# A change to a kernel

A Trainium2 kernel in Tile for eight cores. Each change is traced through the code before it is run; then its result is given, and at the end why.

## The inputs

From the reference program:

~~~python
kernel_name = 'mk_seq_postln_d1_jaxref_r4_2bd950'
~~~

The reference program's inputs, by name, type and shape, before any split over the cores:

~~~text
L0_attn_x: bfloat16 [2, 2048, 256]
L0_attn_time_decay: bfloat16 [256]
L0_attn_time_first: bfloat16 [256]
L0_attn_time_mix_k: bfloat16 [1, 1, 256]
L0_attn_time_mix_v: bfloat16 [1, 1, 256]
L0_attn_time_mix_r: bfloat16 [1, 1, 256]
L0_attn_Wk: bfloat16 [256, 256]
L0_attn_Wv: bfloat16 [256, 256]
L0_attn_Wr: bfloat16 [256, 256]
L0_attn_Wo: bfloat16 [256, 256]
L0_ffn_W1: bfloat16 [8, 256, 1024]
L0_ffn_b1: bfloat16 [8, 1024]
L0_ffn_W2: bfloat16 [8, 1024, 256]
L0_ffn_b2: bfloat16 [8, 256]
L0_ffn_Wg: bfloat16 [256, 8]
L0_ffn_bg: bfloat16 [8]
~~~

## The kernel

This version passes the check below.

~~~python
import numpy as np
import concourse.bass as bass
from concourse import mybir
from concourse.kernels.custom_comms.operand import get_peer_info
from concourse.libnrt import ArmIdentity
BF = mybir.dt.bfloat16
FP = mybir.dt.float32
HF = mybir.dt.float16
I32 = mybir.dt.int32
U32 = mybir.dt.uint32
ALU = mybir.AluOpType
ACT = mybir.ActivationFunctionType
ENG = mybir.EngineType
X = mybir.AxisListType.X
P = 128
T = 512
NT = 4
C = 256
E = 8
F = 1024
NEG = -1.0e30
FLOOR = -1.0e20
WARM = 7
ORDER = [0, 2, 4, 6, 1, 3, 5, 7]
def input_shard_spec():
    return {}
def _rank_table():
    tab = np.zeros((8, 32), np.float32)
    for r in range(8):
        b, q = divmod(r, 4)
        tab[r, 0] = 0.0 if q == 0 else 1.0
        for s in range(8):
            bs, qs = divmod(s, 4)
            if bs == b and qs < q:
                tab[r, 1 + s] = 512.0 * (q - 1 - qs)
                tab[r, 9 + s] = 0.0
            else:
                tab[r, 1 + s] = 0.0
                tab[r, 9 + s] = NEG
    return tab
def _to_rank0(arm):
    by_logical = {ArmIdentity(k, n=128).logical: ArmIdentity(k, n=128).pa for k in range(128)}
    rank = arm.logical % 8
    return rank, get_peer_info(arm.pa, by_logical[arm.logical - rank])
def kernel(tc, ins, outs):
    nc = tc.nc
    out = outs[0][:, :, :].flatten_outer_dims()
    x = ins["L0_attn_x"][:, :, :].flatten_outer_dims()
    tab = nc.inline_tensor(_rank_table(), name="rank_table")
    with (
        tc.sbuf_pool(name="const", bufs=1) as cp,
        tc.sbuf_pool(name="rot", bufs=2) as rp,
        tc.psum_pool(name="ps", bufs=2) as pp,
        tc.manual_schedule(),
    ):
        _body(tc, nc, ins, out, x, tab, cp, rp, pp)
def _body(tc, nc, ins, out, x, tab, cp, rp, pp):
    V, S, G, PE, Q = nc.vector, nc.scalar, nc.gpsimd, nc.tensor, nc.sync
    groups = [list(range(8))]
    def bank(tag, shape, dt=FP, bufs=2):
        return pp.tile(shape, dt, tag=tag, bufs=bufs, name="bank_" + tag)
    def sb(name, shape, dt=FP, tag=None):
        return cp.tile(shape, dt, name=name, tag=tag or name)
    xs = sb("xs", [P, NT, C], BF)
    prow = sb("prow", [6, P], BF)
    prow2 = sb("prow2", [6, P], BF)
    rt = sb("rt", [P, 32])
    wsb = {n: sb("w" + n, [P, 2, C], BF) for n in ("Wk", "Wv", "Wr", "Wo")}
    pid = Q.partition_id()
    S.preload_act_table_set("exp_and_others")
    for n in ("k", "v", "r", "o"):
        S.dma_start(wsb["W" + n][:], ins["L0_attn_W" + n][:, :].rearrange("(o p) c -> p o c", p=P))
    idf = sb("idf", [P, P])
    G.memset(idf[:], 0.0)
    G.affine_select(out=idf[:], in_=idf[:], compare_op=ALU.not_equal, fill=1.0, base=0, pattern=[[-1, P]], channel_multiplier=1)
    for j, n in enumerate(("k", "v", "r")):
        G.dma_start(prow[2 * j : 2 * j + 2, :], ins["L0_attn_time_mix_" + n][:, :, :].flatten().rearrange("(o p) -> o p", p=P))
    G.dma_start(prow2[0:2, :], ins["L0_attn_time_decay"][:].rearrange("(o p) -> o p", p=P))
    G.dma_start(prow2[2:4, :], ins["L0_attn_time_first"][:].rearrange("(o p) -> o p", p=P))
    Q.dma_start(xs[:], x[bass.ds(pid * T, T), :].rearrange("(i p) c -> p i c", p=P))
    Q.dma_start(prow2[4:6, :], x[bass.ds((pid * T + 4095) % 4096, 1), :].rearrange("a (o p) -> (a o) p", p=P))
    Q.dma_start(rt[:], tab[bass.ds(pid, 1), :].partition_broadcast(P))
    wg = sb("wg", [P, 2, E], BF)
    Q.dma_start(wg[:], ins["L0_ffn_Wg"][:, :].rearrange("(o p) e -> p o e", p=P))
    bgr = sb("bgr", [1, E], BF)
    Q.dma_start(bgr[:], ins["L0_ffn_bg"][:].unsqueeze(0))
    brow = sb("brow", [80, P], BF)
    Q.dma_start(brow[0:64, :], ins["L0_ffn_b1"][:, :].rearrange("e (f p) -> (e f) p", p=P))
    Q.dma_start(brow[64:80, :], ins["L0_ffn_b2"][:, :].rearrange("e (f p) -> (e f) p", p=P))
    w1, w2 = {}, {}
    for e in ORDER:
        w1[e] = sb(f"w1_{e}", [P, 2, F], BF)
        w2[e] = sb(f"w2_{e}", [P, 8, C], BF)
    def load_expert(e):
        Q.dma_start(w1[e][:], ins["L0_ffn_W1"][e, :, :].rearrange("(o p) f -> p o f", p=P))
        Q.dma_start(w2[e][:], ins["L0_ffn_W2"][e, :, :].rearrange("(o p) d -> p o d", p=P))
    load_expert(ORDER[0])
    load_expert(ORDER[1])
    wz = sb("wz", [P, T], BF)
    V.memset(wz[:], 0.0)
    idb = sb("idb", [P, P], BF)
    V.tensor_copy(idb[:], idf[:])
    nidb = sb("nidb", [P, P], BF)
    V.tensor_scalar_mul(nidb[:], idf[:], -1.0)
    ones = sb("ones", [P, P], BF)
    V.memset(ones[:], 1.0)
    eps = sb("eps", [P, 1])
    V.memset(eps[:], 1.0e-5)
    iot = sb("iot", [P, 1024], HF)
    G.iota(iot[:], pattern=[[1, 1024]], base=1, channel_multiplier=0, allow_small_or_imprecise_dtypes=True)
    utri = sb("utri", [P, P], BF)
    G.memset(utri[:], 1.0)
    G.affine_select(out=utri[:], in_=utri[:], compare_op=ALU.is_gt, fill=0.0, base=0, pattern=[[1, P]], channel_multiplier=-1)
    tokid = sb("tokid", [P, NT])
    G.iota(tokid[:], pattern=[[128, NT]], base=1, channel_multiplier=1, allow_small_or_imprecise_dtypes=True)
    iota8 = sb("iota8", [P, E])
    G.iota(iota8[:], pattern=[[1, E]], base=0, channel_multiplier=0, allow_small_or_imprecise_dtypes=True)
    every = [sb(f"every{i}", [P, 7, C], BF) for i in range(NT)]
    xr = sb("xr", [P, 2, C + E], BF)
    zr = sb("zr", [P, 2, C + E], BF)
    G.memset(xr[:], 0.0)
    for ct in range(2):
        G.tensor_copy(xr[:, ct, ct * P : (ct + 1) * P], idb[:])
    G.tensor_copy(xr[:, :, C : C + E], wg[:])
    sta = sb("sta", [48, P])
    str_ = sb("str_", [6, P])
    cc = tc.collective(replica_groups=groups, shared_outs=[sta[:]], sems=1)
    c1 = cc.__enter__()
    warm = bank("k", [P, T])
    for _ in range(WARM):
        PE.matmul(warm[:], lhsT=wz[:, 0:P], rhs=wz[:], start=True, stop=True)
    wA, wB, wps = {}, {}, {}
    def w_transpose(n, tag):
        wps[n] = [bank(tag, [P, C], BF) for ct in range(2)]
        for ct in range(2):
            for dt in range(2):
                PE.transpose(wps[n][ct][:, dt * P : (dt + 1) * P], wsb[n][:, dt, ct * P : (ct + 1) * P], idb[:])
        if n != "Wo":
            wA[n] = sb("wA" + n, [P, 2, C], BF)
            wB[n] = sb("wB" + n, [P, 2, C], BF)
    par = sb("par", [P, 6])
    om = sb("om", [P, 6])
    def w_mix(n, dve=(1,)):
        j = "kvr".index(n[1])
        for ct in range(2):
            m = 2 * j + ct
            for w, f in ((wA[n], par), (wB[n], om)):
                if ct in dve:
                    V.tensor_scalar_mul(w[:, ct, :], wps[n][ct][:], f[:, m : m + 1])
                else:
                    S.activation(w[:, ct, :], wps[n][ct][:], ACT.Copy, scale=f[:, m : m + 1])
    w_transpose("Wk", "m")
    pt = bank("a", [P, 6], BF)
    PE.transpose(pt[:], prow[:], idb[0:6, 0:6])
    V.tensor_copy(par[:], pt[:])
    V.tensor_scalar(om[:], par[:], -1.0, 1.0, ALU.mult, ALU.add)
    w_mix("Wk")
    xT = sb("xT", [P, 2, T + 2], BF)
    xps = []
    for ct in range(2):
        ps = bank("e", [P, T], BF)
        for i in range(NT):
            PE.transpose(ps[:, i * P : (i + 1) * P], xs[:, i, ct * P : (ct + 1) * P], idb[:])
        xps.append(ps)
    V.tensor_copy(xT[:, 0, 1 : T + 1], xps[0][:])
    S.copy(xT[:, 1, 1 : T + 1], xps[1][:])
    pt2 = bank("a", [P, 6], BF)
    PE.transpose(pt2[:], prow2[:], idb[0:6, 0:6])
    par2 = sb("par2", [P, 6])
    V.tensor_copy(par2[:], pt2[:])
    V.tensor_scalar_mul(xT[:, :, 0], par2[:, 4:6], rt[:, 0:1])
    wdec = sb("wdec", [P, 2])
    S.activation(wdec[:], par2[:, 0:2], ACT.Exp)
    V.tensor_scalar_mul(wdec[:], wdec[:], -1.0)
    wend = sb("wend", [P, 2])
    V.tensor_scalar_mul(wend[:], wdec[:], float(T))
    ramp = [sb(f"ramp{ct}", [P, T], tag=f"ramp{ct}") for ct in range(2)]
    S.activation(ramp[0][:], iot[:, 0:T], ACT.Copy, scale=wdec[:, 0:1])
    w_transpose("Wv", "m")
    w_mix("Wv")
    S.activation(ramp[1][:], iot[:, 0:T], ACT.Copy, scale=wdec[:, 1:2])
    u = par2[:, 2:4]
    ucl = sb("ucl", [P, 2])
    V.tensor_scalar(ucl[:], u, -1.0, 40.0, ALU.mult, ALU.add)
    cw = sb("cw", [P, 2, E])
    oo = sb("oo", [P, 2, E + 1])
    V.memset(oo[:, :, E : E + 1], FLOOR)
    for ct in range(2):
        V.scalar_tensor_tensor(cw[:, ct, :], rt[:, 1:9], wdec[:, ct : ct + 1], rt[:, 9:17], ALU.mult, ALU.add)
    def project(n, dt, tag, stop=True):
        ps = bank(tag, [P, T])
        ds = slice(dt * P, (dt + 1) * P)
        for ct in range(2):
            PE.matmul(ps[:], lhsT=wA[n][:, ct, ds], rhs=xT[:, ct, 1 : T + 1], start=ct == 0, stop=False)
            PE.matmul(ps[:], lhsT=wB[n][:, ct, ds], rhs=xT[:, ct, 0:T], start=False, stop=stop and ct == 1)
        return ps
    kps = [project("Wk", 0, "k"), project("Wk", 1, "k")]
    vps = [project("Wv", 0, "a")]
    w_transpose("Wr", "m")
    vps.append(project("Wv", 1, "a"))
    st = sb("st", [P, 2, 3])
    top = sb("top", [P, 2])
    no = sb("no", [P, 2])
    g = [sb(f"g{ct}", [P, T], tag=f"g{ct}") for ct in range(2)]
    ge = [sb(f"ge{ct}", [P, T], BF, tag=f"ge{ct}") for ct in range(2)]
    gv = sb("gv", [P, T], BF)
    v = [sb(f"v{ct}", [P, T], BF) for ct in range(2)]
    for ct in range(2):
        V.tensor_tensor_reduce(g[ct][:], kps[ct][:], ramp[ct][:], 1.0, NEG, ALU.subtract, ALU.max, top[:, ct : ct + 1])
        V.tensor_scalar_mul(no[:, ct : ct + 1], top[:, ct : ct + 1], -1.0)
    V.tensor_tensor(st[:, :, 0], top[:], wend[:], ALU.add)
    for ct in range(2):
        S.activation(ge[ct][:], g[ct][:], ACT.Exp, bias=no[:, ct : ct + 1], accum_out=st[:, ct, 1:2])
        S.copy(v[ct][:], vps[ct][:])
    w_mix("Wr")
    for ct in range(2):
        V.scalar_tensor_tensor(gv[:], ge[ct][:], 1.0, v[ct][:], ALU.mult, ALU.mult, accum_out=st[:, ct, 2:3])
    kbs = [project("Wk", 0, "a", stop=False)]
    stp = bank("m", [6, P])
    PE.transpose(stp[:], st[:].rearrange("p a b -> p (a b)"), idf[:])
    V.tensor_copy(str_[:], stp[:])
    inc = c1.remote_dma_broadcast_einops(sta[:], str_[:], remote_sem=c1.sems[0], repeat="R q c -> S (R q) c")
    c1.wait_inc(c1.sems[0], inc, acquire=[sta[:]])
    cc.__exit__(None, None, None)
    yst = [sb(f"yst{j}", [P, 2, T], BF) for j in range(2)]
    oL = [sb(f"oL{ct}", [P, T]) for ct in range(2)]
    th = []
    for ct in range(2):
        V.tensor_tensor_scan(oL[ct][:], wdec[:, ct : ct + 1].to_broadcast([P, T]), kps[ct][:], NEG, ALU.add, ALU.max)
    for ct in range(2):
        rps = project("Wr", ct, "m")
        t_ = sb(f"th{ct}", [P, T], BF)
        S.activation(t_[:], rps[:], ACT.Tanh, scale=0.5)
        G.tensor_scalar(t_[:], t_[:], 1.0, 1.0, ALU.add, ALU.mult)
        th.append(t_)
    kes = [project("Wk", 0, "e", stop=False)]
    S.preload_act_table_set("natural_log_exp_and_others")
    mark = sb("mark", [1, 8])
    Q.dma_start(mark[:], sta[0:1, 0:8])
    for e in ORDER[2:]:
        load_expert(e)
    sp = bank("m", [P, 48])
    PE.transpose(sp[:], sta[:], idf[0:48, 0:48])
    spv = sp[:].rearrange("p (r c k) -> p c r k", r=8, c=2)
    wps["Wo"] = bank("m", [P, 2, C], BF)
    for ct in range(2):
        for dt in range(2):
            PE.transpose(wps["Wo"][:, ct, dt * P : (dt + 1) * P], wsb["Wo"][:, dt, ct * P : (ct + 1) * P], idb[:])
    kbs.append(project("Wk", 1, "a", stop=False))
    ob = sb("ob", [P, 2, T + 2], BF)
    V.tensor_tensor(oo[:, :, 0:E], cw[:], spv[:, :, :, 0], ALU.add)
    V.reduce_max(ob[:, :, 0], oo[:], axis=X)
    for ct in range(2):
        V.scalar_tensor_tensor(ob[:, ct, 1 : T + 1], ramp[ct][:], ob[:, ct, 0:1], oL[ct][:], ALU.add, ALU.max)
        if ct == 0:
            V.tensor_tensor(oo[:], oo[:], ob[:, :, 0:1].to_broadcast([P, 2, E + 1]), ALU.subtract)
            S.activation(oo[:], oo[:], ACT.Exp)
            S.activation(zr[:, :, 0:C], wps["Wo"][:], ACT.Copy, scale=0.5)
    pq = sb("pq", [P, 2, 2, E])
    for k in range(2):
        V.tensor_tensor(pq[:, k, :, :], oo[:, :, 0:E], spv[:, :, :, 1 + k], ALU.mult)
    pq0 = sb("pq0", [P, 2, 2])
    V.reduce_sum(pq0[:], pq[:], axis=X)
    a2p = []
    for ct in range(2):
        if ct == 1:
            kes.append(project("Wk", 1, "e", stop=False))
        cur, nxt = ob[:, ct, 0:T], ob[:, ct, 1 : T + 1]
        ap_ = bank("k", [P, T])
        PE.matmul(kbs[ct][:], lhsT=nidb[:], rhs=nxt, start=False, stop=True)
        PE.matmul(ap_[:], lhsT=idb[:], rhs=cur, start=True, stop=False)
        PE.matmul(ap_[:], lhsT=nidb[:], rhs=nxt, start=False, stop=True)
        PE.matmul(kes[ct][:], lhsT=nidb[:], rhs=cur, start=False, stop=True)
        a2p.append(ap_)
    a2 = [sb(f"a2{ct}", [P, T], tag=f"g{ct}") for ct in range(2)]
    b2 = [sb(f"b2{ct}", [P, T], BF) for ct in range(2)]
    ee = [sb(f"ee{ct}", [P, T], BF, tag=f"ge{ct}") for ct in range(2)]
    bv = [sb(f"bv{ct}", [P, T], BF) for ct in range(2)]
    ev = [sb(f"ev{ct}", [P, T], BF) for ct in range(2)]
    qp = [sb(f"qp{ct}", [P, 2, T + 2], BF) for ct in range(2)]
    den = [sb(f"den{ct}", [P, T], BF) for ct in range(2)]
    lden = [sb(f"lden{ct}", [P, T], tag=f"ramp{ct}") for ct in range(2)]
    rec = [sb(f"rec{ct}", [P, T], BF) for ct in range(2)]
    thr = [sb(f"thr{ct}", [P, T], BF) for ct in range(2)]
    num = [sb(f"num{ct}", [P, T], BF) for ct in range(2)]
    z = [sb(f"z{ct}", [P, T], BF) for ct in range(2)]
    def scan(ct, k, add):
        V.tensor_tensor_scan(qp[ct][:, k, 1 : T + 1], a2[ct][:], add[:], pq0[:, k, ct : ct + 1], ALU.mult, ALU.add)
    for ct in range(2):
        G.tensor_copy(qp[ct][:, :, 0], pq0[:, :, ct])
        S.activation(b2[ct][:], kbs[ct][:], ACT.Exp)
        S.activation(a2[ct][:], a2p[ct][:], ACT.Exp, bias=wdec[:, ct : ct + 1])
        V.tensor_scalar(kes[ct][:, 0:1], kes[ct][:, 0:1], ucl[:, ct : ct + 1], None, ALU.min)
        S.activation(ee[ct][:], kes[ct][:], ACT.Exp, bias=u[:, ct : ct + 1])
        if ct == 0:
            wot = sb("wot", [P, 2, C], BF)
            S.activation(wot[:], wsb["Wo"][:], ACT.Copy, scale=0.5)
            V.tensor_tensor(bv[0][:], b2[0][:], v[0][:], ALU.mult)
            scan(0, 0, b2[0])
            V.tensor_scalar_min(ee[0][:], ee[0][:], 1.0e18)
            G.tensor_tensor(ev[0][:], ee[0][:], v[0][:], ALU.mult)
            V.tensor_tensor(den[0][:], qp[0][:, 0, 0:T], ee[0][:], ALU.add)
            scan(0, 1, bv[0])
    G.tensor_tensor(bv[1][:], b2[1][:], v[1][:], ALU.mult)
    S.activation(lden[0][:], den[0][:], ACT.Ln)
    S.activation(rec[0][:], lden[0][:], ACT.Exp, scale=-1.0)
    G.tensor_tensor(thr[0][:], th[0][:], rec[0][:], ALU.mult)
    scan(1, 0, b2[1])
    V.tensor_scalar_min(ee[1][:], ee[1][:], 1.0e18)
    V.tensor_tensor(den[1][:], qp[1][:, 0, 0:T], ee[1][:], ALU.add)
    S.activation(lden[1][:], den[1][:], ACT.Ln)
    S.activation(rec[1][:], lden[1][:], ACT.Exp, scale=-1.0)
    G.tensor_tensor(thr[1][:], th[1][:], rec[1][:], ALU.mult)
    V.tensor_tensor(ev[1][:], ee[1][:], v[1][:], ALU.mult)
    scan(1, 1, bv[1])
    V.tensor_tensor(num[0][:], qp[0][:, 1, 0:T], ev[0][:], ALU.add)
    V.tensor_tensor(z[0][:], num[0][:], thr[0][:], ALU.mult)
    V.tensor_tensor(num[1][:], qp[1][:, 1, 0:T], ev[1][:], ALU.add)
    V.tensor_tensor(z[1][:], num[1][:], thr[1][:], ALU.mult)
    wogp = bank("m", [P, 2, E])
    for ct in range(2):
        for dt in range(2):
            PE.matmul(wogp[:, ct, :], lhsT=wot[:, dt, ct * P : (ct + 1) * P], rhs=wg[:, dt, :], start=dt == 0, stop=dt == 1)
    S.copy(zr[:, :, C : C + E], wogp[:])
    gp = bank("m", [P, 2, E])
    for dt in range(2):
        PE.matmul(gp[:, 0, :], lhsT=ones[:], rhs=wg[:, dt, :], start=dt == 0, stop=dt == 1)
    PE.matmul(gp[:, 1, :], lhsT=ones[0:1, :], rhs=bgr[:], start=True, stop=True)
    gsb = sb("gsb", [P, 2, E])
    S.activation(gsb[:, 0, :], gp[:, 0, :], ACT.Copy, scale=-1.0)
    S.copy(gsb[:, 1, :], gp[:, 1, :])
    bt = bank("m", [P, 80], BF)
    PE.transpose(bt[:], brow[:], idb[0:80, 0:80])
    bias = sb("bias", [P, 80])
    S.copy(bias[:], bt[:])
    def warm(k, rhs=None):
        ps = bank("e", [P, T])
        for _ in range(k):
            PE.matmul(ps[:], lhsT=wz[:, 0:P], rhs=wz[:] if rhs is None else rhs, start=True, stop=True)
    x1 = sb("x1", [P, NT, C], BF)
    mv = sb("mv", [P, NT, 2])
    rstd = sb("rstd", [P, NT])
    nmr = sb("nmr", [P, NT])
    aps = []
    for i in range(NT):
        ps = bank("mk"[i % 2], [P, C + E])
        for ct in range(2):
            PE.matmul(ps[:], lhsT=xT[:, ct, 1 + i * P : 1 + (i + 1) * P], rhs=xr[:, ct, :], start=ct == 0, stop=False)
        aps.append(ps)
    for dt in range(2):
        if dt == 1:
            warm(2, z[0][:])
        for i in range(NT):
            PE.matmul(aps[i][:], lhsT=z[dt][:, i * P : (i + 1) * P], rhs=zr[:, dt, :], start=False, stop=dt == 1)
    warm(16)
    def bc_t(a, n=NT):
        return a.unsqueeze(2).to_broadcast([P, n, E])
    def bc_e(a, n=NT):
        return a.unsqueeze(1).to_broadcast([P, n, E])
    lg = sb("lg", [P, NT, E])
    tmp = sb("tmp", [P, NT, E])
    mx = sb("mx", [P, NT, E])
    ix = sb("ix", [P, NT, E], U32)
    for i in range(NT):
        bs = rp.tile([P, 6], FP, name="bs")
        V.bn_stats(bs[:], aps[i][:, 0:C])
        V.bn_aggr(mv[:, i, :], bs[:])
    S.activation(rstd[:], mv[:, :, 1], ACT.Ln, bias=eps[:])
    S.activation(rstd[:], rstd[:], ACT.Exp, scale=-0.5)
    for i in range(NT):
        V.scalar_tensor_tensor(lg[:, i, :], gsb[:, 0, :], mv[:, i, 0:1], aps[i][:, C : C + E], ALU.mult, ALU.add)
    V.scalar_tensor_tensor(nmr[:], mv[:, :, 0], -1.0, rstd[:], ALU.mult, ALU.mult)
    V.tensor_tensor(lg[:], lg[:], bc_t(rstd[:]), ALU.mult)
    V.tensor_tensor(lg[:], lg[:], bc_e(gsb[:, 1, :]), ALU.add)
    for i in range(NT):
        S.activation(x1[:, i, :], aps[i][:, 0:C], ACT.Identity, scale=rstd[:, i : i + 1], bias=nmr[:, i : i + 1])
    S.preload_act_table_set("gelu_and_others")
    for i in range(NT):
        V.max(mx[:, i, :], lg[:, i, :])
    for i in range(NT):
        V.max_index(ix[:, i, :], mx[:, i, :], lg[:, i, :])
    oh = sb("oh", [P, 2, NT, E])
    for k in range(2):
        V.tensor_tensor(oh[:, k, :, :], bc_e(iota8[:]), bc_t(ix[:, :, k]), ALU.is_equal)
    mask = sb("mask", [P, NT, E], BF)
    V.tensor_tensor(mask[:], oh[:, 0, :, :], oh[:, 1, :, :], ALU.add)
    cntp = bank("a", [P, E])
    for i in range(NT):
        PE.matmul(cntp[:], lhsT=ones[:], rhs=mask[:, i, :], start=i == 0, stop=i == NT - 1)
    posp = bank("a", [P, NT, E])
    for i in range(NT):
        for j in range(i):
            PE.matmul(posp[:, i, :], lhsT=ones[:], rhs=mask[:, j, :], start=j == 0, stop=False)
        PE.matmul(posp[:, i, :], lhsT=utri[:], rhs=mask[:, i, :], start=i == 0, stop=True)
    cnti = sb("cnti", [1, E], I32)
    V.tensor_scalar_max(cnti[:], cntp[0:1, :], 1.0)
    lpos = sb("lpos", [P, NT, E])
    V.scalar_tensor_tensor(lpos[:], posp[:], 1.0, mask[:], ALU.add, ALU.mult)
    ds_ = {}
    def one_hot(n):
        ds_[n] = d = rp.tile([P, NT, T], BF, name="d")
        for i in range(NT):
            V.tensor_scalar(d[:, i, :].shape_from_register(shp["dve", ORDER[n]]), iot[:, 0:T].shape_from_register(shp["dve", ORDER[n]]), lpos[:, i, ORDER[n] : ORDER[n] + 1], None, ALU.is_equal)
    skip = "a count of at most 512 tokens, clamped to 1 from below"
    _, cv = nc.values_load_multi_w_load_instructions(cnti[0:1, :], engines=[ENG.PE, ENG.Activation, ENG.DVE], min_val=1, max_val=512, skip_runtime_bounds_check_because=skip)
    shp = {}
    def shapes(n):
        e = ORDER[n]
        for eng, nm in ((PE, "pe"), (S, "act"), (V, "dve")):
            r_ = eng.shape_register(e)
            eng.move_shape([r_], [[(1, cv[e])]])
            shp[nm, e] = r_
    xgs = {}
    def gather(n, h):
        e = ORDER[n]
        if h == 0:
            xgs[n] = rp.tile([P, 2, T], BF, name="xg")
        ps = bank("m", [P, T])
        for i in range(NT):
            PE.matmul(ps[:].shape_from_register(shp["pe", e]), lhsT=x1[:, i, h * P : (h + 1) * P], rhs=ds_[n][:, i, :].shape_from_register(shp["pe", e]), start=i == 0, stop=i == NT - 1)
        if n == 0 and h == 1:
            S.activation(xgs[n][:, h, :].shape_from_register(shp["act", e]), ps[:].shape_from_register(shp["act", e]), ACT.Copy)
        else:
            V.tensor_copy(xgs[n][:, h, :].shape_from_register(shp["dve", e]), ps[:].shape_from_register(shp["dve", e]))
    shapes(0)
    one_hot(0)
    gather(0, 0)
    gather(0, 1)
    for n in range(1, E):
        shapes(n)
    one_hot(1)
    cnts = sb("cnts", [P, E])
    incl = sb("incl", [P, E])
    sto = sb("sto", [P, E])
    sti = sb("sti", [1, E], I32)
    gpos = sb("gpos", [P, NT, E])
    gk = sb("gk", [P, 2, NT])
    wk = sb("wk", [P, 2, NT])
    tw = sb("tw", [P, 2, NT, 2], HF)
    by_order = dict(two=2)
    V.tensor_copy(cnts[:].rearrange("p (two a) -> p two a", **by_order), cntp[:].rearrange("p (a two) -> p two a", **by_order))
    V.tensor_tensor_scan(incl[:], ones[:, 0:E], cnts[:], 0.0, ALU.mult, ALU.add)
    V.tensor_tensor(sto[:].rearrange("p (a two) -> p two a", **by_order), incl[:].rearrange("p (two a) -> p two a", **by_order), cnts[:].rearrange("p (two a) -> p two a", **by_order), ALU.subtract)
    V.tensor_copy(sti[:], sto[0:1, :])
    skip = "a prefix sum of the 1024 choices"
    _, sv = nc.values_load_multi_w_load_instructions(sti[0:1, :], engines=[ENG.Pool], min_val=0, max_val=1024, skip_runtime_bounds_check_because=skip)
    _, svl = nc.values_load_multi_w_load_instructions(sti[0:1, 7:8], engines=[ENG.DVE], min_val=0, max_val=1024, skip_runtime_bounds_check_because=skip)
    dg = [sb(f"dg{k}", [P, NT, 1024], HF) for k in range(2)]
    tws = sb("tws", [P, 8, 2])
    dT = sb("dT", [P, 8, T], BF)
    def slots_a():
        V.tensor_tensor(gpos[:], lpos[:], bc_e(sto[:]), ALU.add)
        for k in range(2):
            V.tensor_tensor(tmp[:], gpos[:], oh[:, k, :, :], ALU.mult)
            V.reduce_sum(gk[:, k, :], tmp[:], axis=X)
        V.tensor_tensor(wk[:, 1, :], mx[:, :, 1], mx[:, :, 0], ALU.subtract)
        S.activation(wk[:, 1, :], wk[:, 1, :], ACT.Tanh, scale=0.5)
        V.tensor_scalar(wk[:, 0, :], wk[:, 1, :], -0.5, 0.5, ALU.mult, ALU.add)
        V.tensor_scalar(wk[:, 1, :], wk[:, 1, :], 0.5, 0.5, ALU.mult, ALU.add)
        for k in range(2):
            V.tensor_copy(tw[:, k, :, 0], tokid[:])
            V.tensor_copy(tw[:, k, :, 1], wk[:, k, :])
    def slots_b(k, i):
        V.tensor_scalar(dg[k][:, i, :], iot[:], gk[:, k, i : i + 1], None, ALU.is_equal)
    def slots_c():
        twp = bank("m", [P, 8, 2])
        for b in range(8):
            for k in range(2):
                for i in range(NT):
                    PE.matmul(twp[:, b, :], lhsT=dg[k][:, i, b * P : (b + 1) * P], rhs=tw[:, k, i, :], start=k == 0 and i == 0, stop=k == 1 and i == NT - 1)
        V.tensor_copy(tws[:], twp[:])
    def slots_d(b):
        V.tensor_scalar(dT[:, b, :], iot[:, 0:T], tws[:, b, 0:1], tws[:, b, 1:2], ALU.is_equal, ALU.mult)
    extra = {n: [] for n in range(E)}
    extra[0] = [slots_a]
    for j in range(8):
        extra[1 + j // 3].append(lambda j=j: slots_b(j // 4, j % 4))
    extra[4] = [slots_c, lambda: slots_d(0), lambda: slots_d(1)]
    for b in range(2, 8):
        extra[5 + (b - 2) // 3].append(lambda b=b: slots_d(b))
    for t_ in (*yst, *every):
        G.memset(t_[:], 0.0)
    ys = sb("ys", [P, 2, 1024 + T], BF)
    cc = tc.collective(replica_groups=groups, shared_outs=[t[:] for t in every], sems=NT)
    c2 = cc.__enter__()
    yp, a = {}, {}
    def mm1(n, f):
        e = ORDER[n]
        if f == 0:
            yp[n] = [bank("ae"[n % 2], [P, T]) for h in range(2)]
        hp = bank("kkm"[(8 * n + f) % 3], [P, T])
        for h in range(2):
            PE.matmul(hp[:].shape_from_register(shp["pe", e]), lhsT=w1[e][:, h, f * P : (f + 1) * P], rhs=xgs[n][:, h, :].shape_from_register(shp["pe", e]), start=h == 0, stop=h == 1)
        a[n, f] = t_ = rp.tile([P, T], BF, tag="a", bufs=6, name="a")
        S.activation(t_[:].shape_from_register(shp["act", e]), hp[:].shape_from_register(shp["act", e]), ACT.Gelu if e % 2 == 0 else ACT.Silu, bias=bias[:, e * 8 + f : e * 8 + f + 1])
    def mm2(n, f):
        e = ORDER[n]
        for h in range(2):
            PE.matmul(yp[n][h][:].shape_from_register(shp["pe", e]), lhsT=w2[e][:, f, h * P : (h + 1) * P], rhs=a[n, f][:].shape_from_register(shp["pe", e]), start=f == 0, stop=f == 7)
        if f == 7:
            yt_ = yst[n % 2]
            for h in range(2):
                V.tensor_scalar(yt_[:, h, :].shape_from_register(shp["dve", e]), yp[n][h][:].shape_from_register(shp["dve", e]), bias[:, 64 + 2 * e + h : 65 + 2 * e + h], None, ALU.add)
            if n < E - 1:
                G.tensor_copy(ys[:, :, bass.ds(sv[e], T)], yt_[:])
            else:
                V.tensor_copy(ys[:, :, bass.ds(svl[0], T)], yt_[:])
    LAG = 2
    for s in range(8 * E + LAG):
        n, f = divmod(s, 8)
        if n < E:
            mm1(n, f)
        if s >= LAG:
            mm2(*divmod(s - LAG, 8))
        if n < E - 1 and f in (3, 5):
            gather(n + 1, f // 4)
        if n < E - 2 and f == 2:
            one_hot(n + 2)
        if n < E and f in (4, 6, 7) and extra[n]:
            extra[n].pop(0)()
    def warm_end(k):
        ps = bank("k", [P, T])
        for _ in range(k):
            PE.matmul(ps[:], lhsT=wz[:, 0:P], rhs=wz[:], start=True, stop=True)
    warm_end(5)
    yt = sb("yt", [P, 8, C], BF)
    for b in range(8):
        ps = bank("ke"[b % 2], [P, C], BF)
        for h in range(2):
            PE.transpose(ps[:, h * P : (h + 1) * P], ys[:, h, b * P : (b + 1) * P], idb[:])
        (V.tensor_copy if b % 2 == 0 else S.copy)(yt[:, b, :], ps[:])
    S.preload_act_table_set("natural_log_exp_and_others")
    mine = [sb(f"mine{i}", [P, C], BF) for i in range(NT)]
    mv2 = sb("mv2", [P, NT, 2])
    rs2 = sb("rs2", [P, NT])
    pso = []
    for i in range(NT):
        ps = bank("ma"[i % 2], [P, C])
        PE.matmul(ps[:], lhsT=idb[:], rhs=x1[:, i, :], start=True, stop=False)
        for b in range(8):
            PE.matmul(ps[:], lhsT=dT[:, b, i * P : (i + 1) * P], rhs=yt[:, b, :], start=False, stop=b == 7)
        pso.append(ps)
    def finish(i):
        V.tensor_scalar(mine[i][:], pso[i][:], mv2[:, i, 0:1], rs2[:, i : i + 1], ALU.subtract, ALU.mult)
        Q.dma_start(out[i * P : (i + 1) * P, :], mine[i][:])
        for arm in tc.SwitchCoreId([ENG.Pool], n=128):
            rank, to = _to_rank0(arm)
            if rank:
                c2.remote_dma(every[i][:, rank - 1, :], mine[i][:], remote_sem=c2.sems[i], pid=to.peer_pid, routing_id=to.peer_routing_id, dma_engine_mask=to.peer_dma_mask)
            else:
                if i == 0:
                    c2.wait_entry_barrier(synchronizes=[])
                c2.wait_inc(c2.sems[i], 3 * 16 + 4 * 8, acquire=[every[i][:]])
    for i in range(NT):
        bs = rp.tile([P, 6], FP, name="bs")
        V.bn_stats(bs[:], pso[i][:])
        V.bn_aggr(mv2[:, i, :], bs[:])
        S.activation(rs2[:, i : i + 1], mv2[:, i, 1:2], ACT.Ln, bias=eps[:])
        S.activation(rs2[:, i : i + 1], rs2[:, i : i + 1], ACT.Exp, scale=-0.5)
        if i:
            finish(i - 1)
    finish(NT - 1)
    for i in range(NT):
        Q.dma_start(out[T:, :].rearrange("(r t) c -> t r c", t=T)[i * P : (i + 1) * P, :, :], every[i][:])
    cc.__exit__(None, None, None)
~~~

## The check

Each version is built for the chip and then run in the instruction-level simulator with its race detector on. The run must end, and the outputs must be finite and agree with the reference within bounds. A version can fail by a data race, a semaphore race, a deadlock, NaN or inf, wrong values, a read of memory that it has not written, or a refusal by the build. The simulator fills memory that was never written with NaN and refuses most reads of bytes that still belong to an earlier tile. Tile gives a tile its slot at its first write; tiles of one tag take their slots in the order in which the code first writes them, while other ready work may be reordered; a deadlock over slots is found when the kernel is built.

## Change 1, to the kernel above

~~~diff
--- before.py
+++ after.py
@@ -302,21 +302,6 @@
             V.tensor_tensor(den[0][:], qp[0][:, 0, 0:T], ee[0][:], ALU.add)
             scan(0, 1, bv[0])
     G.tensor_tensor(bv[1][:], b2[1][:], v[1][:], ALU.mult)
-    S.activation(lden[0][:], den[0][:], ACT.Ln)
-    S.activation(rec[0][:], lden[0][:], ACT.Exp, scale=-1.0)
-    G.tensor_tensor(thr[0][:], th[0][:], rec[0][:], ALU.mult)
-    scan(1, 0, b2[1])
-    V.tensor_scalar_min(ee[1][:], ee[1][:], 1.0e18)
-    V.tensor_tensor(den[1][:], qp[1][:, 0, 0:T], ee[1][:], ALU.add)
-    S.activation(lden[1][:], den[1][:], ACT.Ln)
-    S.activation(rec[1][:], lden[1][:], ACT.Exp, scale=-1.0)
-    G.tensor_tensor(thr[1][:], th[1][:], rec[1][:], ALU.mult)
-    V.tensor_tensor(ev[1][:], ee[1][:], v[1][:], ALU.mult)
-    scan(1, 1, bv[1])
-    V.tensor_tensor(num[0][:], qp[0][:, 1, 0:T], ev[0][:], ALU.add)
-    V.tensor_tensor(z[0][:], num[0][:], thr[0][:], ALU.mult)
-    V.tensor_tensor(num[1][:], qp[1][:, 1, 0:T], ev[1][:], ALU.add)
-    V.tensor_tensor(z[1][:], num[1][:], thr[1][:], ALU.mult)
     wogp = bank("m", [P, 2, E])
     for ct in range(2):
         for dt in range(2):
@@ -337,22 +322,38 @@
         ps = bank("e", [P, T])
         for _ in range(k):
             PE.matmul(ps[:], lhsT=wz[:, 0:P], rhs=wz[:] if rhs is None else rhs, start=True, stop=True)
+    aps = []
+    for i in range(NT):
+        ps = bank("mk"[i % 2], [P, C + E])
+        for ct in range(2):
+            PE.matmul(ps[:], lhsT=xT[:, ct, 1 + i * P : 1 + (i + 1) * P], rhs=xr[:, ct, :], start=ct == 0, stop=False)
+        aps.append(ps)
+    warm(7)
+    S.activation(lden[0][:], den[0][:], ACT.Ln)
+    S.activation(rec[0][:], lden[0][:], ACT.Exp, scale=-1.0)
+    scan(1, 0, b2[1])
+    V.tensor_scalar_min(ee[1][:], ee[1][:], 1.0e18)
+    V.tensor_tensor(den[1][:], qp[1][:, 0, 0:T], ee[1][:], ALU.add)
+    S.activation(lden[1][:], den[1][:], ACT.Ln)
+    S.activation(rec[1][:], lden[1][:], ACT.Exp, scale=-1.0)
+    G.tensor_tensor(num[0][:], qp[0][:, 1, 0:T], ev[0][:], ALU.add)
+    G.tensor_tensor(ev[1][:], ee[1][:], v[1][:], ALU.mult)
+    G.tensor_tensor(thr[0][:], th[0][:], rec[0][:], ALU.mult)
+    scan(1, 1, bv[1])
+    V.tensor_tensor(num[1][:], qp[1][:, 1, 0:T], ev[1][:], ALU.add)
+    V.tensor_tensor(thr[1][:], th[1][:], rec[1][:], ALU.mult)
+    V.tensor_tensor(z[1][:], num[1][:], thr[1][:], ALU.mult)
+    V.tensor_tensor(z[0][:], num[0][:], thr[0][:], ALU.mult)
+    for t_ in (*yst, *every):
+        G.memset(t_[:], 0.0)
     x1 = sb("x1", [P, NT, C], BF)
     mv = sb("mv", [P, NT, 2])
     rstd = sb("rstd", [P, NT])
     nmr = sb("nmr", [P, NT])
-    aps = []
-    for i in range(NT):
-        ps = bank("mk"[i % 2], [P, C + E])
-        for ct in range(2):
-            PE.matmul(ps[:], lhsT=xT[:, ct, 1 + i * P : 1 + (i + 1) * P], rhs=xr[:, ct, :], start=ct == 0, stop=False)
-        aps.append(ps)
-    for dt in range(2):
-        if dt == 1:
-            warm(2, z[0][:])
+    for dt in (1, 0):
         for i in range(NT):
-            PE.matmul(aps[i][:], lhsT=z[dt][:, i * P : (i + 1) * P], rhs=zr[:, dt, :], start=False, stop=dt == 1)
-    warm(16)
+            PE.matmul(aps[i][:], lhsT=z[dt][:, i * P : (i + 1) * P], rhs=zr[:, dt, :], start=False, stop=dt == 0)
+    warm(14)
     def bc_t(a, n=NT):
         return a.unsqueeze(2).to_broadcast([P, n, E])
     def bc_e(a, n=NT):
@@ -361,10 +362,11 @@
     tmp = sb("tmp", [P, NT, E])
     mx = sb("mx", [P, NT, E])
     ix = sb("ix", [P, NT, E], U32)
-    for i in range(NT):
-        bs = rp.tile([P, 6], FP, name="bs")
-        V.bn_stats(bs[:], aps[i][:, 0:C])
-        V.bn_aggr(mv[:, i, :], bs[:])
+    bst = sb("bst", [P, NT, 6])
+    for i in range(NT):
+        V.bn_stats(bst[:, i, :], aps[i][:, 0:C])
+    for i in range(NT):
+        V.bn_aggr(mv[:, i, :], bst[:, i, :])
     S.activation(rstd[:], mv[:, :, 1], ACT.Ln, bias=eps[:])
     S.activation(rstd[:], rstd[:], ACT.Exp, scale=-0.5)
     for i in range(NT):
@@ -392,6 +394,7 @@
         for j in range(i):
             PE.matmul(posp[:, i, :], lhsT=ones[:], rhs=mask[:, j, :], start=j == 0, stop=False)
         PE.matmul(posp[:, i, :], lhsT=utri[:], rhs=mask[:, i, :], start=i == 0, stop=True)
+    warm(3)
     cnti = sb("cnti", [1, E], I32)
     V.tensor_scalar_max(cnti[:], cntp[0:1, :], 1.0)
     lpos = sb("lpos", [P, NT, E])
@@ -426,8 +429,8 @@
     one_hot(0)
     gather(0, 0)
     gather(0, 1)
-    for n in range(1, E):
-        shapes(n)
+    warm(2)
+    shapes(1)
     one_hot(1)
     cnts = sb("cnts", [P, E])
     incl = sb("incl", [P, E])
@@ -453,6 +456,7 @@
         for k in range(2):
             V.tensor_tensor(tmp[:], gpos[:], oh[:, k, :, :], ALU.mult)
             V.reduce_sum(gk[:, k, :], tmp[:], axis=X)
+    def slots_w():
         V.tensor_tensor(wk[:, 1, :], mx[:, :, 1], mx[:, :, 0], ALU.subtract)
         S.activation(wk[:, 1, :], wk[:, 1, :], ACT.Tanh, scale=0.5)
         V.tensor_scalar(wk[:, 0, :], wk[:, 1, :], -0.5, 0.5, ALU.mult, ALU.add)
@@ -472,14 +476,11 @@
     def slots_d(b):
         V.tensor_scalar(dT[:, b, :], iot[:, 0:T], tws[:, b, 0:1], tws[:, b, 1:2], ALU.is_equal, ALU.mult)
     extra = {n: [] for n in range(E)}
-    extra[0] = [slots_a]
+    extra[0] = [slots_w, slots_a]
     for j in range(8):
         extra[1 + j // 3].append(lambda j=j: slots_b(j // 4, j % 4))
-    extra[4] = [slots_c, lambda: slots_d(0), lambda: slots_d(1)]
-    for b in range(2, 8):
-        extra[5 + (b - 2) // 3].append(lambda b=b: slots_d(b))
-    for t_ in (*yst, *every):
-        G.memset(t_[:], 0.0)
+    for b in range(8):
+        extra[4 + (b + 1) // 3].append(lambda b=b: slots_d(b))
     ys = sb("ys", [P, 2, 1024 + T], BF)
     cc = tc.collective(replica_groups=groups, shared_outs=[t[:] for t in every], sems=NT)
     c2 = cc.__enter__()
@@ -512,11 +513,14 @@
             mm1(n, f)
         if s >= LAG:
             mm2(*divmod(s - LAG, 8))
-        if n < E - 1 and f in (3, 5):
+        if n < E - 1 and f in (2, 4):
             gather(n + 1, f // 4)
-        if n < E - 2 and f == 2:
+        if n < E - 2 and f == 5:
+            shapes(n + 2)
             one_hot(n + 2)
-        if n < E and f in (4, 6, 7) and extra[n]:
+        if s == 8 * 4 + 2:
+            slots_c()
+        if n < E and f in (0, 6, 7) and extra[n]:
             extra[n].pop(0)()
     def warm_end(k):
         ps = bank("k", [P, T])
~~~

### Trace

1. Hunks in order.
   - The WKV tail (`lden`, `rec`, `thr`, `scan(1, ...)`, `num`, `z`) leaves its old place after `bv[1]`.
   - It returns after `aps` opens (PSUM tags `m`, `k`) and `warm(7)` (tag `e`). `num[0]` and `ev[1]` go to Pool and `thr[1]` to DVE. The memsets of `yst` and `every` follow it.
   - The z matmuls run `for dt in (1, 0)`, with `stop=dt == 0`; `warm(16)` becomes `warm(14)`.
   - `bs` becomes `bst`, [P, 4, 6] fp32, 96 bytes per partition.
   - `warm(3)` is added after `posp`, and `warm(2)` after `gather(0, 1)`. Of the old `for n in range(1, E)` loop, only `shapes(1)` stays up front.
   - `slots_a` is split at `def slots_w():`.
   - `extra` is refilled: `slots_c` leaves it and `slots_d(b)` goes to `extra[4 + (b + 1) // 3]`. The late memsets go.
   - In the loop, gathers move to f 2 and 4, `shapes` and `one_hot` to f 5, `slots_c` to s 34, and pops to f 0, 6, 7.

2. Moved tail, cross-engine order. Could in-order queues form a cycle? DVE runs `scan(1, 0)`, the `ee[1]` min, `den[1]`, `scan(1, 1)`, `num[1]`, `thr[1]`, `z[1]`, `z[0]`. Pool runs `num[0]`, `ev[1]`, `thr[0]`. ACT runs `lden[0]`, `rec[0]`, `lden[1]`, `rec[1]`.
   - `num[1]` waits for Pool's `ev[1]`, which needs `ee[1]` after the min, earlier on DVE.
   - Pool's `num[0]` needs `scan(0, 1, bv[0])`, earlier on DVE, and `ev[0]`, earlier on Pool.
   - `z[0]` needs `thr[0]`, which needs `rec[0]`, ACT's second of these.
   Every wait points to something written earlier in the code, and each queue issues in that order, so there is no cycle.

3. Pool operands. `num[0]`, `ev[1]` and `thr[0]` use only SBUF tiles (`qp`, `ev`, `ee`, `v`, `th`, `rec`). The Trainium skill's PSUM page bars Pool from PSUM, and none of these operands is there. `qp[0][:, 1, 0]` is filled by `G.tensor_copy(qp[ct][:, :, 0], pq0[:, :, ct])` and the rest by the scan.

4. `aps` opening before the tail. Tag `m` receives `wogp`, `gp`, `bt`, `aps[0]`, `aps[2]`: `aps[0]` follows `gp`, read by the two `gsb` writes, and `aps[2]` follows `bt`, read by `S.copy(bias[:], bt[:])`. Both sets of reads are ACT work ahead of `lden[0]`. Tag `k` held `a2p[0]` and `a2p[1]`, read by the `a2` activations above. `warm(7)` needs the slot of `kes[0]`, released after `ee[0]`. All of this is upstream of the tail.

5. Accumulation with `dt` 1 then 0. Each `aps[i]` has its own bank, opened with `start=ct == 0` over `xr`. The four adds then are xr 0, xr 1, z[1], z[0], and the last carries stop. `warm` writes only its own `e` bank, so its start cannot clear bits of `aps`. The sum has the same terms.

6. `bst`. Rows 0 to 3 are each written by `bn_stats` before the second loop's `bn_aggr` reads them. The tile is new under its own tag and fully written.

7. Memsets moved earlier. `yst` and `every` have tags of their own. The memsets still precede `tc.collective(...)` for c2 and every write to `yst` in `mm2`, so the zero fill remains in front of them.

8. `shapes` made lazy. Is any `shp` key used before it is set? `shapes(0)` precedes `one_hot(0)`, and `shapes(1)` precedes `one_hot(1)`. Trip n 0, f 5 sets n 2, used by `gather(2, 0)` at n 1, f 2. Trip n 5, f 5 sets n 7, used by `gather(7, 0)` at n 6, f 2. Each key is set in time.

9. `d` and `xg` rotation, two slots each. `one_hot(2)` at s 5 takes the slot of `d` 0, whose readers, the gathers of n 0, are long issued. `one_hot(7)` at s 45 takes the slot of `d` 5, gathered at s 34 and 36. `gather(n + 1, f // 4)` gives h 0 at f 2 and h 1 at f 4, so the tile exists before its second half. `xgs[n + 1]` replaces `xgs[n - 1]`, whose last matmul was at f 7 of n - 1.

10. Front of the `extra` queue. Pops at f 0, 6, 7 give at most three per expert. n 0: `slots_w` at s 0, `slots_a` at s 6. `slots_w` still holds the `wk` and `tw` writes; `gk` is written at s 6 and first read by `slots_b(0, 0)` at s 8. n 1 pops j 0 to 2 at s 8, 14, 15; n 2 pops j 3 to 5; n 3 pops j 6 at s 24 and j 7 at s 30. So all of `dg` and `tw` is written before `slots_c` at s 34.

11. Back of the queue. Which expert holds which b? (b + 1) // 3 is 0 for b 0 and 1, 1 for b 2, 3 and 4, and 2 for b 5, 6 and 7. So `extra[4]` is [d(0), d(1)], and `extra[5]` and `extra[6]` hold three each.
    `extra[4]` has no placeholder for f 0. At s 32, `divmod(32, 8)` is (4, 0): the test `f in (0, 6, 7) and extra[n]` holds, and `extra[4].pop(0)()` calls `slots_d(0)`.

12. Who has written `tws` by then? `slots_d(0)` reads `tws[:, 0, 0:1]` and `tws[:, 0, 1:2]` as per-partition scalars. The only write is `V.tensor_copy(tws[:], twp[:])` inside `slots_c`, called once under `if s == 8 * 4 + 2`, at s 34. `tws = sb("tws", [P, 8, 2])` has a tag of its own and no memset.
    Could dependency tracking hold the read back until s 34? The write comes later in the code than the read, so it is a later overwrite, not the read's producer. The read at s 32 is of a tile never written, which does not even have a slot yet.

13. Remaining slots. `slots_d(1)` pops at s 38, after s 34; b 2 to 4 pop at s 40, 46, 47 and b 5 to 7 at s 48, 54, 55. Only b 0 is early. `slots_c` takes an `m` bank just after `gather(5, 0)` took one; DVE copies each out in the same order, so no slot cycle appears there.

14. Weighing. The moved tail, the reordered accumulation, the lazy shapes and the rotations all close. The fault is `slots_d(0)` at s 32, two trips ahead of the sole writer of `tws`. It is fixed by program order, so it occurs on every schedule. Any wrong `dT[:, 0, :]` would follow only after that read. The forecast is a failure on a read of never-written memory.

Verdict before the run: it reads memory that it has not written, or goes out of bounds (chance of passing: 3 in 100).

### Result

The version read memory that it had not written, or went out of bounds.

~~~text
concourse.bass_interp.WorkerFailure: Worker process crashed during simulation: 1 (exit code 1), 2 (exit code 1), 3 (exit code 1), 4 (exit code 1), 5 (exit code 1), 6 (exit code 1), 7 (exit code 1), 8 (exit code 1)
Worker 1 raised RuntimeError: Attempt to read data for sbuf tensor tws_700 (id: 141) accessed memory that's uninitialized
(The other workers' errors are in this exception's `raised`, and on stderr.)
~~~

## Trying a fix

Steps 11 and 12 found it: `tws_700` is the tile `tws`, read by `slots_d(0)` at s 32, before `slots_c` writes it at s 34. A repair must leave the f 0 pop of expert 4 empty; one placeholder does so and keeps `slots_c` in place.

~~~diff
--- before.py
+++ after.py
@@ -478,4 +478,5 @@
     extra = {n: [] for n in range(E)}
     extra[0] = [slots_w, slots_a]
+    extra[4] = [lambda: None]
     for j in range(8):
         extra[1 + j // 3].append(lambda j=j: slots_b(j // 4, j % 4))
~~~

`extra[4]` becomes placeholder, d(0), d(1), popped at s 32, 38 and 39; every `slots_d` now follows `slots_c` at s 34. The other six keep s 40, 46, 47, 48, 54 and 55, so all eight parts of `dT` are written before the combine. No tile or bank is added. What remains is a second fault in the moved tail or in the lazy shapes that the early stop hid, which looks unlikely. Chance of passing: 90 in 100.

The patched version passed the check.

The run confirms that no read of unwritten data remains; it was not made on a chip. The patch cures the fault and gives up only the f 0 pop of expert 4. "A repair must leave the f 0 pop of expert 4 empty" is too strong: calling `slots_c` at s 32 would also do by the code, since it stands before the pop and `dg` and `tw` are complete by s 30. No hunk was tested alone.

## Why change 1 failed

The deciding rule is the check's: a read like this one, of per-partition scalars on DVE, needs an earlier write of the same bytes, and a write later in the code cannot be the read's producer. Before the change the queue itself kept the order: `slots_c` stood first in `extra[4]`, so `slots_d(0)` could not be popped before it, whatever the pop trips were.

A chip would be harmed too: by the code, `dT[:, 0, :]` would be built from stale SBUF and enters the sum of every token tile through `lhsT=dT[:, b, i * P : (i + 1) * P]`. Not run.

The trace in hindsight. The forecast was right, and steps 11 and 12 decided it. The recount of `extra` holds: two entries for expert 4, three each for 5 and 6, and in the failing version `slots_d(1)` does pop at s 38.

Step 12's "which does not even have a slot yet" follows the check's rule that a tile gets its slot at its first write, but the message does not test it: the build accepted the read, and what the run shows missing is the data.

The patched version keeps the moved tail, the reversed `dt` loop, the lazy `shapes` and the rotations, and it passed, which settles those doubts for the check.

To carry over. When a change moves a producer out of a work queue to a fixed loop trip, with or without new pop trips, list each pop by trip number and check that the first consumer comes after the producer's call, in a later trip or further down in the same trip.
